# A change to a kernel

A Trainium2 kernel in raw Bass. Each change is traced through the code before it is run; then its result is given, and at the end why.

## The inputs

From the reference program:

~~~python
kernel_name = 'mk_flamingo_gated_d1_seqx_r8_0f966a'
~~~

The reference program's inputs, by name, type and shape:

~~~text
x: float32 [8, 256, 128]
ctx_1024: float32 [8, 64, 128]
g_xattn: float32 [1]
g_ffn: float32 [1]
L0_xattn_Wq: float32 [128, 128]
L0_xattn_Wkv: float32 [128, 256]
L0_xattn_Wout: float32 [128, 128]
L0_xattn_bout: float32 [128]
L0_ffn_Wg: float32 [128, 8]
L0_ffn_bg: float32 [8]
L0_ffn_W1: float32 [8, 128, 512]
L0_ffn_W2: float32 [8, 128, 512]
L0_ffn_W3: float32 [8, 512, 128]
~~~

## The kernel

This version passes the check below. Parts that the changes do not touch are left out, as marked.

~~~python
import concourse.bass as bass
from concourse import mybir
from contextlib import ExitStack
def flamingo_gated_block(nc, x, ctx, g_xattn, g_ffn, wq, wk, wv, wout, bout, wg, bg, w1, w2, w3,
                         slots_dram, answers_dram, out):
    fp32, bf16 = mybir.dt.float32, mybir.dt.bfloat16
    i32, u32 = mybir.dt.int32, mybir.dt.uint32
    ALU = mybir.AluOpType
    ACT = mybir.ActivationFunctionType
    AX = mybir.AxisListType
    B, N, D = x.shape
    M = ctx.shape[1]
# ... lines 13 to 15 left out
    UNITS = 2 * B
    KEYS = M + N
    T = B * N
    TILES = T // 128
    GROUPS = ((0, 1), (1, 1), (2, 2), (4, 2), (6, 2))
    GROUP_OF = [g for g, (_, n) in enumerate(GROUPS) for _ in range(n)]
    STORES = B // 2
    E, _, H = w1.shape
    HC = H // 128
    TOPK = 2
# ... lines 26 to 37 left out
    ROW = D + 2
# ... lines 39 to 43 left out
    with es:
        def sb(name, shape, dt=fp32):
            return es.enter_context(nc.sbuf_tensor(name, shape, dt))
        def sem(name):
            return es.enter_context(nc.semaphore(name))
        PS = es.enter_context(nc.psum_tensor("PS", [128, 8, 512], fp32))
        xs = sb("xs", [128, TILES, D])
# ... lines 51 to 56 left out
        wqs = sb("wqs", [128, D])
        wks = sb("wks", [128, D])
        wvs = sb("wvs", [128, D])
        wos = sb("wos", [128, D])
        bb = sb("bb", [128, D])
        minus = sb("minus", [1, KEYS], bf16)
        wgs = sb("wgs", [128, E])
        bg2 = sb("bg2", [128, 2, E])
# ... lines 65 to 68 left out
        ident = sb("ident", [128, 128])
# ... lines 70 to 76 left out
        iotak = sb("iotak", [128, 4, E], u32)
# ... lines 78 to 83 left out
        mv2 = sb("mv2", [128, 2, 2, 2])
        veps2 = sb("veps2", [128, 2, 2])
        rstd2 = sb("rstd2", [128, 2, 2])
# ... lines 87 to 91 left out
        rows = sb("rows", [128, B, TOPK, 2, ROW])
        lg = sb("lg", [128, 2, E])
        top = sb("top", [128, 2, 8])
        topi = sb("topi", [128, 2, 8], u32)
        oh = sb("oh", [128, 4, E], bf16)
        base = sb("base", [128, 2, E])
        e01 = sb("e01", [128, 2])
        s01 = sb("s01", [128, 2])
        invert2 = sb("invert2", [128, 2])
# ... lines 101 to 106 stand in the diff
        xn = [ptf[:, o + 2 * D * i:o + 2 * D * i + 2 * D].rearrange("p (t d) -> p t d", d=D) for i in range(2)]
        o += 4 * D
        ctxs = ptf[:, o:o + 4 * D].rearrange("p (t d) -> p t d", d=D)
        rowsf = rows[:, :, :, :, :].rearrange("p b k t c -> p (b k t c)")
        rest = [work[:, 0:N + KEYS]] + [rowsf[:, (N + KEYS) * i:(N + KEYS) * (i + 1)] for i in range(B - 1)]
        rq = [v[:, 0:N] for v in rest]
        rk = [v[:, N:N + KEYS] for v in rest]
        att = work[:, 0:4 * D].rearrange("p (a m v c) -> p a m v c", a=2, v=2, m=2 * UP)
        ots = work[:, 2 * N:4 * N].rearrange("p (a n) -> p a n", a=2)
        attT = work[:, 4 * N:5 * N]
        h2t = work[:, 5 * N:6 * N]
        def keys_of(r, g):
            b0, n = GROUPS[g]
            return kst[r, b0 * PAIRS * KEYS:(b0 + n) * PAIRS * KEYS].rearrange("p (g b k) -> p g b k", g=PAIRS, b=n)
        def queries_of(r, g):
            b0, n = GROUPS[g]
# ... lines 123 to 129 left out
        ex = room(E * ST_TILES * ROW).rearrange("p (e s c) -> p e s c", e=E, s=ST_TILES)
# ... lines 131 to 133 left out
        yr = room(2 * ST_TILES * D).rearrange("p (a s d) -> p a s d", a=2, s=ST_TILES)
# ... lines 135 to 142 left out
        def vplaces(p0, p1, b, chunk, n):
            v = vp[p0:p1, (b * 3 + chunk) * 2 * PAIRS * VB:(b * 3 + chunk + n) * 2 * PAIRS * VB]
            return bass.AP(tensor=v.tensor, offset=v.offset,
                           ap=[v.ap[0], [2 * VB, n * PAIRS], [VB + HD + 1, 2], [1, HD]])
        def vones(p0, p1, b, chunk, par, n):
            v = vp[p0:p1, (b * 3 + chunk) * 2 * PAIRS * VB + par * VB + 9 * par + HD:
                   (b * 3 + chunk) * 2 * PAIRS * VB + par * VB + 9 * par + HD + 1]
            return bass.AP(tensor=v.tensor, offset=v.offset,
                           ap=[v.ap[0], [3 * 2 * PAIRS * VB, B - b], [2 * VB, n * PAIRS]])
        w_in = sem("w_in")
        x_in = [sem(f"x_in{g}") for g in range(len(GROUPS))]
# ... lines 154 to 158 left out
        fixed_in = [sem(f"fixed_in{g}") for g in range(len(GROUPS))]
        consts = sem("consts")
# ... lines 161 to 164 left out
        stat = sem("stat")
        eps_added = sem("eps_added")
        rstd_ready = sem("rstd_ready")
# ... lines 168 to 184 left out
        stack_in = [sem(f"stack_in{g}") for g in range(len(GROUPS))]
# ... lines 186 to 198 left out
        att_done = sem("att_done")
# ... lines 200 to 202 left out
        x1_done = sem("x1_done")
        tanh_done = sem("tanh_done")
        h2_ready = sem("h2_ready")
        h2T_ready = sem("h2T_ready")
        h2T_done = sem("h2T_done")
        lg_ready = sem("lg_ready")
        route = sem("route")
        top_ready = sem("top_ready")
        oh_ready = sem("oh_ready")
        e01_done = sem("e01_done")
        pos_ready = sem("pos_ready")
        wts_done = sem("wts_done")
        picked = sem("picked")
# ... lines 216 to 221 stand in the diff
        ex_in = [sem(f"ex_in{e}") for e in range(E)]
        xT_ready = sem("xT_ready")
        xT_done = sem("xT_done")
        h_ready = sem("h_ready")
        gate_done = sem("gate_done")
# ... lines 227 to 229 left out
        yo_ready = sem("yo_ready")
        last_ready = sem("last_ready")
        yr_done = sem("yr_done")
        added = sem("added")
        stored = sem("stored")
# ... lines 235 to 241 stand in the diff
        AT_S1 = -2 * SL
        AT_MAX = -2 * SL + 2
        AT_MT = -SL + 4
        AT_MROW = -SL + 5
        AT_S2 = 0
        AT_EXP = 1
        AT_SEL = (9, 17)
        AT_PV = tuple(SL + 5 + 2 * i for i in range(5))
        AT_OTS = SL + 15
        AT_OT = 2 * SL + 4
        AT_INV = 2 * SL + 5
        AT_NORM = 2 * SL + 6
        AT_ATTT = 2 * SL + 8
        AT_ATTC = 2 * SL + 10
        AT_PROJ = 2 * SL + 12
        AT_X1 = 2 * SL + 14
        AT_STAT = (2 * SL + 15, 3 * SL + 1)
        AT_RSTD = 3 * SL + 1
        AT_TOK = 3 * SL + 6
        AT_H2T = 3 * SL + 8
        AT_H2C = 3 * SL + 10
        AT_LG = 3 * SL + 12
        AT_TOP = (3 * SL + 14, 3 * SL + 15, 4 * SL + 1, 4 * SL + 3)
        AT_E01 = 4 * SL + 2
        AT_WTS = 4 * SL + 6
# ... lines 267 to 289 stand in the diff
        MISC = PS[:, 7, N:2 * N]
# ... lines 291 to 297 stand in the diff
            b = U // 2
            return GROUP_OF[b], b - GROUPS[GROUP_OF[b]][0], UP * (U % 2)
        places = nc.dram_tensor("places", (SLOTS, ROW), fp32, kind="Internal").ap()
        block = es.enter_context(nc.Block())
        def load_q(eng, g, par, r, landed):
            row = 64 * par + HD * r
            b0, n = GROUPS[g]
# ... lines 305 to 308 left out
        def load_k(eng, g, par, r, landed):
            row = 64 * par + HD * r
            b0, n = GROUPS[g]
# ... lines 312 to 336 left out
        def _(sp):
            def load_tokens(g):
                b0, n = GROUPS[g]
                sp.dma_start(xs[:, 2 * b0:2 * (b0 + n), :], x_tiles(x)[:, 2 * b0:2 * (b0 + n), :]).then_inc(x_in[g], 16)
# ... lines 341 to 346 left out
            for s, w in ((gx, g_xattn.partition_broadcast(128)), (gf, g_ffn.partition_broadcast(128)), (wgs, wg),
                         (bg2[:, 0, :], bg.partition_broadcast(128)), (bg2[:, 1, :], bg.partition_broadcast(128)),
# ... lines 349 to 353 left out
            def load_minus(g):
                b0, n = GROUPS[g]
                for par in range(2):
                    mn = minus[:, :]
                    sp.dma_start(kst[64 * par + QROW:64 * par + KROWS, b0 * PAIRS * KEYS:(b0 + n) * PAIRS * KEYS]
                                 .rearrange("p (a k) -> p a k", k=KEYS),
                                 bass.AP(tensor=mn.tensor, offset=mn.offset,
                                         ap=[mn.ap[0], [0, n * PAIRS], [1, KEYS]])).then_inc(fixed_in[g], 16)
            sp.wait_ge(consts, 4)
# ... lines 363 to 382 left out
            def store_tokens(g):
                sp.wait_ge(x1_done, 2 * g + 2)
                sp.dma_start(x_tiles(out)[:, 4 * g:4 * g + 4, :], xs[:, 4 * g:4 * g + 4, :]).then_inc(stored, 16)
# ... lines 386 to 407 left out
            sp.wait_ge(st_ready, 2 * UP * UNITS)
# ... lines 409 to 418 left out
            sp.wait_ge(added, 16 * ST_TILES * E)
        @block.gpsimd
        def _(pool):
            nc.gpsimd.memset(ident[:, :], 0.0).then_inc(consts, 1)
            pool.wait_ge(consts, 1)
            nc.gpsimd.affine_select(out=ident[:, :], in_=ident[:, :], compare_op=ALU.not_equal, fill=1.0, base=0,
                                    pattern=[[-1, 128]], channel_multiplier=1).then_inc(consts, 1)
            nc.gpsimd.memset(half[:, :], -0.5).then_inc(consts, 1)
            nc.gpsimd.memset(minus[:, :], -1.0).then_inc(consts, 1)
            def rstd_of(g):
                b0, n = GROUPS[g]
                t0, t1 = 2 * b0, 2 * (b0 + n)
                pool.wait_ge(stat, 2 * t1)
                nc.gpsimd.tensor_scalar(veps[:, t0:t1], mv[:, t0:t1, 1], 1.0, EPS, ALU.mult, ALU.add
                                        ).then_inc(eps_added, 1)
                pool.wait_ge(eps_added, g + 1)
                nc.gpsimd.tensor_tensor(rstd[:, t0:t1], veps[:, t0:t1], half[:, 0:t1 - t0], ALU.pow
                                        ).then_inc(rstd_ready, 1)
            def third_parts(b):
                pool.wait_ge(q2_done, b + 1)
                nc.gpsimd.tensor_tensor(qp[:, 2, b, :], rq[b], qp[:, 1, b, :], ALU.subtract).then_inc(q3_done, 1)
                pool.wait_ge(k2_done, b + 1)
                nc.gpsimd.tensor_tensor(kp[:, 2, b, :], rk[b], kp[:, 1, b, :], ALU.subtract).then_inc(k3_done, 1)
            rstd_of(0)
            nc.gpsimd.memset(qmask[:, :], 0.0).then_inc(consts, 1)
            nc.gpsimd.memset(ones[:, :], 1.0).then_inc(consts, 1)
            nc.gpsimd.memset(kmask[:, :], BEYOND).then_inc(consts, 1)
            nc.gpsimd.memset(blank[:, :, :], 0.0).then_inc(consts, 1)
            rstd_of(1)
            pool.wait_ge(consts, 8)
            def masks(p0, step):
                qv, kv = qmask[p0:p0 + 64, :], kmask[p0:p0 + 64, :]
                nc.gpsimd.affine_select(out=qv, in_=qv, compare_op=ALU.not_equal, fill=(EVEN, ODD)[step], base=step,
                                        pattern=[[-1, 128]], channel_multiplier=2).then_inc(consts, 1)
                nc.gpsimd.affine_select(out=kv, in_=kv, compare_op=ALU.is_ge, fill=(NEXT, 0.0)[step], base=step - 2,
                                        pattern=[[1, 128]], channel_multiplier=-2).then_inc(consts, 1)
# ... lines 455 to 463 left out
            pool.wait_ge(consts, 10)
            masks(0, 1)
            pool.wait_ge(consts, 12)
            masks(64, 0)
            pool.wait_ge(consts, 14)
            masks(64, 1)
            pool.wait_ge(consts, 16)
# ... lines 471 to 476 left out
            nc.gpsimd.affine_select(out=tri[:, :], in_=ones[:, :], compare_op=ALU.is_ge, fill=0.0, base=0,
                                    pattern=[[1, 128]], channel_multiplier=-1).then_inc(consts, 1)
            nc.gpsimd.iota(iotak[:, :, :].bitcast(i32), pattern=[[0, 4], [1, E]], base=0, channel_multiplier=0
                           ).then_inc(consts, 1)
            nc.gpsimd.memset(invert2[:, :], -1.0).then_inc(consts, 1)
            nc.gpsimd.iota(base[:, 0, :], pattern=[[T, E]], base=-1, channel_multiplier=0,
                           allow_small_or_imprecise_dtypes=True).then_inc(consts, 1)
            nc.gpsimd.memset(lastrow[:, :], 0.0).then_inc(consts, 1)
# ... lines 485 to 490 stand in the diff
            pool.wait_ge(k2_done, B)
            for b in range(2, B):
                third_parts(b)
            pool.wait_ge(q3_done, B)
            pool.wait_ge(k3_done, B)
            nc.gpsimd.iota(rows[:, :, :, :, D:D + 1].rearrange("p b k t c -> p (b k t) c").bitcast(i32),
                           pattern=[[2 * 128, B], [0, TOPK], [128, 2], [0, 1]], base=0,
                           channel_multiplier=1).then_inc(consts, 1)
            pool.wait_ge(small_in, 16 * 10)
            pool.wait_ge(tanh_done, 1)
            nc.gpsimd.tensor_scalar(bb[:, :], bb[:, :], tgx[:, 0:1], None, ALU.mult).then_inc(bias_scaled, 1)
            def add_bias(b):
# ... lines 503 to 506 left out
                xv = xs[:, 2 * b:2 * b + 2, :]
                nc.gpsimd.tensor_tensor(xv, xv, bass.AP(tensor=bv.tensor, offset=bv.offset,
                                                        ap=[bv.ap[0], [0, 2], [1, D]]), ALU.add
                                        ).then_inc(bias_added, 1)
            def clear_slots(e):
                if e == 0:
                    pool.wait_ge(consts, N_CONSTS)
# ... lines 514 to 522 left out
                nc.gpsimd.affine_select(out=mid, in_=mid, compare_op=ALU.is_ge, fill=0.0, base=0,
                                        pattern=[[0, UP], [1, 128]], channel_multiplier=-1).then_inc(sel_done, 1)
            def norm_batch(b):
                pool.wait_ge(stat, S_STAT + 4 * (b + 1))
                nc.gpsimd.tensor_scalar(veps2[:, b % 2, :], mv2[:, b % 2, :, 1], 1.0, EPS, ALU.mult, ALU.add
                                        ).then_inc(eps_added, 1)
# ... lines 529 to 534 stand in the diff
                                                rstd2[:, b % 2, t:t + 1], -1.0, ALU.mult, ALU.mult)
                c.then_inc(rstd_ready, 1)
            def weights(b):
                pool.wait_ge(e01_done, b + 1)
                nc.gpsimd.tensor_scalar(s01[:, :], e01[:, :], 1.0, 1.0, ALU.mult, ALU.add).then_inc(wts_done, 1)
                pool.wait_ge(wts_done, S_WTS * b + 1)
                nc.gpsimd.tensor_tensor(rows[:, b, 0, :, D + 1], s01[:, :], invert2[:, :], ALU.pow).then_inc(wts_done, 1)
                pool.wait_ge(wts_done, S_WTS * b + 2)
                nc.gpsimd.tensor_tensor(rows[:, b, 1, :, D + 1], e01[:, :], rows[:, b, 0, :, D + 1], ALU.mult
                                        ).then_inc(wts_done, 1)
            def send_rows(b, n):
                k, t = n // 2, n % 2
                if n == 0:
# ... lines 548 to 554 stand in the diff
                        ap=dest[:, b % 2, 2 * t + k:2 * t + k + 1], axis=0),
                    in_=rows[:, b, k, t, :], in_offset=None,
                    bounds_check=SLOTS - 1, oob_is_err=False).then_inc(sent[b % 2], 16)
            for tick in range(-1, UNITS + 7):
                for slot in range(SL):
                    if slot == 4 and tick + 1 in BATCHES:
                        add_bias(tick + 1)
                    if slot == 5 and 0 <= tick < E // 2:
                        clear_slots(2 * tick)
                        clear_slots(2 * tick + 1)
# ... lines 565 to 581 stand in the diff
                    pool.wait_ge(stored, 16 * STORES)
                else:
                    pool.wait_ge(added, 16 * ST_TILES * e)
                for s in range(ST_TILES):
                    pool.wait_ge(yr_done, ST_TILES * e + s + 1)
                    n = 128 if s < ST_TILES - 1 else LAST
                    nc.gpsimd.indirect_dma_start(
                        out=tokens, out_offset=bass.IndirectOffsetOnAxis(
                            ap=ex[0:n, e, s, D:D + 1].bitcast(u32), axis=0),
                        in_=yr[0:n, e % 2, s, :], in_offset=None,
                        bounds_check=T - 1, oob_is_err=False, compute_op=ALU.add).then_inc(added, 16)
        @block.scalar
        def _(act):
# ... lines 595 to 597 left out
            act.dma_start(xs[:, 4:8, :], x_tiles(x)[:, 4:8, :]).then_inc(x_in[2], 16)
# ... lines 599 to 602 left out
            nc.scalar.copy(vp[:, v0:].rearrange("p (a c) -> p a c", a=16),
                           bass.AP(tensor=zv.tensor, offset=zv.offset, ap=[zv.ap[0], [0, 16], [1, nz]])
                           ).then_inc(vp_zeroed, 1)
            act.wait_ge(ctxT_ready, 1)
            nc.scalar.copy(hcat[:, :, 0:M], PS[:, 7, :].rearrange("p (b m) -> p b m", m=M)).then_inc(ctxT_done, 1)
            def tokens_turned(b):
                act.wait_ge(tr_ready, b + 1)
                nc.scalar.copy(hcat[:, b, M:KEYS], PS[:, b % 2, 0:N]).then_inc(hT_ready, 1)
            tokens_turned(0)
            tokens_turned(1)
            for b in range(B):
                act.wait_ge(q_ready, b + 1)
                nc.scalar.copy(qp[:, 0, b, :], PS[:, 2 + b % 2, 0:N]).then_inc(q1_done, 1)
                act.wait_ge(k_ready, b + 1)
                nc.scalar.copy(kp[:, 0, b, :], PS[:, 4 + b % 2, 0:KEYS]).then_inc(k1_done, 1)
# ... lines 618 to 620 left out
                v = PS[:, 6 + b % 2, :]
                nc.scalar.copy(vplaces(0, 128, b, 0, 2), v[:, 0:256].rearrange("p (g q d) -> p g q d", q=2, d=HD))
                nc.scalar.copy(vplaces(64, 128, b, 2, 1),
                               PS[64:128, 6 + b % 2, 256:384].rearrange("p (g q d) -> p g q d", q=2, d=HD)
# ... lines 625 to 638 left out
            def exponentials(U, h):
# ... lines 640 to 643 left out
                nc.scalar.activation(pt[:, U % 2, h, :], PS[:, 4 + h % 2, :], ACT.Exp, scale=SCALE
                                     ).then_inc(exp_done, 1)
            def values_out(V):
                act.wait_ge(pv_done, V + 1)
                if V == 0:
                    act.wait_ge(q3_done, B)
                    act.wait_ge(k3_done, B)
                if V >= 2:
                    act.wait_ge(oT_ready, V - 1)
                nc.scalar.copy(ots[:, V % 2, :], O).then_inc(ot_done, 1)
            def attention_out(b):
# ... lines 655 to 657 left out
                nc.scalar.copy(attT, MISC).then_inc(attT_done, 1)
            def tokens_turned_again(b):
                act.wait_ge(h2T_ready, b + 1)
                nc.scalar.copy(h2t, MISC).then_inc(h2T_done, 1)
            def tokens_out(b):
                act.wait_ge(rstd_ready, len(GROUPS) + 2 * b + 2)
                for i in range(2):
                    xv = xs[:, 2 * b + i, :]
                    c = nc.scalar.activation(rows[:, b, :, i, 0:D],
                                             bass.AP(tensor=xv.tensor, offset=xv.offset, ap=[xv.ap[0], [0, TOPK], [1, D]]),
                                             ACT.Identity, scale=rstd2[:, b % 2, i:i + 1],
                                             bias=shift2[:, b % 2, i:i + 1])
                c.then_inc(h2_ready, 1)
# ... lines 671 to 676 left out
                c.then_inc(e01_done, 1)
            for tick in range(-1, UNITS + 7):
                for slot in range(SL):
                    for h in range(2 * UP):
                        if (U := due(tick, slot, AT_EXP + 4 * (h // 2) + h % 2)) in EVERY:
# ... lines 682 to 696 stand in the diff
            def tokens_in(e):
                act.wait_ge(xT_ready, e + 1)
                if e >= 2:
                    act.wait_ge(h_ready, HC * (e - 1))
                nc.scalar.copy(xT[:, e % 2, :], PS[:, e % 2, 0:CAP]).then_inc(xT_done, 1)
            def answers_copied(e):
# ... lines 703 to 705 left out
                nc.scalar.copy(yT, PS[:, 6, 0:CAP]).then_inc(yT_done, 1)
            tokens_in(0)
            for e in range(E):
                for c in range(HC):
# ... lines 710 to 712 left out
                    if c == HC - 1 and e + 1 < E:
# ... lines 714 to 717 left out
                    nc.scalar.activation(gate[:, n % 2, :], PS[:, 2 + n % 2, 0:CAP], ACT.Silu).then_inc(gate_done, 1)
        @block.vector
        def _(dve):
            nc.vector.memset(zeros[:, :], 0.0).then_inc(zeros_set, 1)
            nc.vector.memset(vp[:, 0:B // 2 * VBLKS * VB], 0.0).then_inc(vp_zeroed, 1)
            def stats_of(g):
                b0, n = GROUPS[g]
                t0, t1 = 2 * b0, 2 * (b0 + n)
                dve.wait_ge(x_in[g], 16)
                if g >= 1:
                    dve.wait_ge(stat, 2 * t0)
                for t in range(t0, t1):
                    nc.vector.bn_stats(stats[:, t - t0, :], xs[:, t, :]).then_inc(stat, 1)
                for t in range(t0, t1):
                    dve.wait_ge(stat, t0 + t + 1)
                    nc.vector.bn_aggr(mv[:, t, :], stats[:, t - t0, :]).then_inc(stat, 1)
            def norm_tokens(b):
                dve.wait_ge(rstd_ready, GROUP_OF[b] + 1)
                if b >= 2:
                    dve.wait_ge(tr_ready, b - 1)
                for i in range(2):
                    t = 2 * b + i
                    c = nc.vector.tensor_scalar(xn[b % 2][:, i, :], xs[:, t, :], mv[:, t, 0:1], rstd[:, t:t + 1],
                                                ALU.subtract, ALU.mult)
                c.then_inc(xn_ready, 1)
            def parts(b):
                dve.wait_ge(q1_done, b + 1)
                nc.vector.tensor_tensor(rq[b], PS[:, 2 + b % 2, 0:N], qp[:, 0, b, :], ALU.subtract
                                        ).then_inc(rq_done, 1)
                dve.wait_ge(k1_done, b + 1)
                nc.vector.tensor_tensor(rk[b], PS[:, 4 + b % 2, 0:KEYS], kp[:, 0, b, :], ALU.subtract
# ... lines 749 to 760 left out
            nc.vector.tensor_copy(identb[:, :], ident[:, :]).then_inc(cast, 1)
# ... lines 762 to 768 left out
            def maxima(U, p):
# ... lines 770 to 774 left out
                nc.vector.tensor_reduce(mxb[:, U % 2, 0, :, p], PS[:, a:a + 2, 0:192], axis=AX.X, op=ALU.max)
                nc.vector.tensor_reduce(mxb[:, U % 2, 1, :, p], PS[:, a:a + 2, 192:512], axis=AX.X,
                                        op=ALU.max).then_inc(max_done, 1)
            def invert(V):
                dve.wait_ge(oT_ready, V + 1)
                nc.vector.reciprocal(rec[:, :, :, :], OT[:, :, :, HD:2 * HD + 2:HD + 1]).then_inc(rec_done, 1)
            def normalize(V):
                b = V // 2
                dve.wait_ge(rec_done, V + 1)
                if b >= 2 and V % 2 == 0:
                    dve.wait_ge(attT_ready, b - 1)
                rv = rec[:, :, :, :]
                nc.vector.tensor_tensor(
                    att[:, b % 2, :, V % 2, :].rearrange("p m (q d) -> p m q d", q=2),
                    PS[:, 7, 0:N].rearrange("p (m c) -> p m c", c=VW)[:, :, 0:2 * HD + 2]
                    .rearrange("p m (q d) -> p m q d", q=2)[:, :, :, 0:HD],
                    bass.AP(tensor=rv.tensor, offset=rv.offset, ap=[rv.ap[0], [2, 2 * UP], [1, 2], [0, HD]]),
                    ALU.mult).then_inc(att_done, 1)
            def tokens_norm(b, step):
                base = S_STAT + 4 * b
                if step == 0:
# ... lines 796 to 799 left out
                    v = xs[:, 2 * b:2 * b + 2, :]
                    nc.vector.scalar_tensor_tensor(v, MISC.rearrange("p (t d) -> p t d", t=2), tgx[:, 0:1], v,
                                                   ALU.mult, ALU.add).then_inc(x1_done, 1)
                if step == 1:
                    dve.wait_ge(x1_done, b + 1)
                    for i in range(2):
                        nc.vector.bn_stats(stats[:, i, :], xs[:, 2 * b + i, :]).then_inc(stat, 1)
                if step == 2:
                    for i in range(2):
                        dve.wait_ge(stat, base + i + 1)
# ... lines 810 to 818 stand in the diff
                        dve.wait_ge(e01_done, b)
                    for t in range(2):
                        c = nc.vector.max(top[:, t, :], lg[:, t, :])
                    c.then_inc(top_ready, 1)
                if step == 2:
                    dve.wait_ge(top_ready, b + 1)
                    for t in range(2):
                        c = nc.vector.max_index(topi[:, t, :], top[:, t, :], lg[:, t, :])
                    c.then_inc(route, 1)
                if step == 3:
                    if b == 0:
                        dve.wait_ge(consts, N_CONSTS)
                    dve.wait_ge(route, r + 2)
# ... lines 832 to 834 left out
                    nc.vector.tensor_tensor(oh[:, :, :].rearrange("p (t k) e -> p t k e", k=TOPK),
                                            iotak[:, :, :].rearrange("p (t k) e -> p t k e", k=TOPK),
                                            bass.AP(tensor=iv.tensor, offset=iv.offset,
                                                    ap=[iv.ap[0], [8, 2], [1, TOPK], [0, E]]),
                                            ALU.is_equal).then_inc(oh_ready, 1)
            def destinations(b, step):
                if step == 0:
# ... lines 842 to 844 left out
                    nc.vector.tensor_tensor(ohp[:, :, :].rearrange("p (t k) e -> p t k e", k=TOPK),
                                            bass.AP(tensor=pv.tensor, offset=pv.offset,
                                                    ap=[pv.ap[0], [E, 2], [0, TOPK], [1, E]]),
                                            oh[:, :, :].rearrange("p (t k) e -> p t k e", k=TOPK),
                                            ALU.mult).then_inc(picked, 1)
                    nc.vector.tensor_copy(base[:, (b + 1) % 2, :], pv[:, 1, :]).then_inc(base_ready, 1)
                if step == 1:
                    dve.wait_ge(picked, b + 1)
                    if b >= 2:
# ... lines 854 to 878 stand in the diff
                dve.wait_ge(gate_done, n + 1)
                nc.vector.tensor_tensor(hid[:, e % 2, c, :], PS[:, 4 + n % 2, 0:CAP], gate[:, n % 2, :],
                                        ALU.mult).then_inc(hid_done, 1)
            def weighted(e):
                if e < E - 1:
# ... lines 884 to 886 left out
                for s in range(ST_TILES):
                    n = 128 if s < ST_TILES - 1 else LAST
                    if e == E - 1:
                        dve.wait_ge(last_ready, s + 1)
                    answers = PS[0:n, 7, 128 * s:128 * s + D] if e < E - 1 else PS[0:n, s % 2, 0:D]
                    nc.vector.tensor_scalar(yr[0:n, e % 2, s, :], answers,
                                            ex[0:n, e, s, D + 1:D + 2], tgf[0:n, 0:1], ALU.mult, ALU.mult
                                            ).then_inc(yr_done, 1)
            for e in range(E):
# ... lines 896 to 899 left out
            weighted(E - 1)
        @block.tensor
        def _(pe):
            def transpose(src, n, bank):
                for i in range(n):
                    c = nc.tensor.transpose(PS[:, bank, 128 * i:128 * i + 128], src[:, i, :], ident[:, :])
                return c
# ... lines 907 to 911 left out
            pe.wait_ge(consts, 2)
# ... lines 913 to 918 left out
            for b in range(B):
# ... lines 920 to 922 left out
                nc.tensor.matmul(PS[:, 2 + b % 2, 0:N], wqs[:, :], hcat[:, b, M:KEYS], start=True, stop=True
# ... lines 924 to 926 left out
                nc.tensor.matmul(PS[:, 4 + b % 2, 0:KEYS], wks[:, :], hcat[:, b, :], start=True, stop=True
# ... lines 928 to 930 left out
                for i, k0 in enumerate((0, 128, 192)):
                    c = nc.tensor.matmul(PS[:, 6 + b % 2, 128 * i:128 * i + 128], hcat[:, b, k0:k0 + 128], wvs[:, :],
# ... lines 933 to 936 left out
            def keep_active(bank, n):
                ov = ones[:, :]
                for _ in range(n):
                    nc.tensor.matmul(PS[:, bank, :], ones[:, :],
                                     bass.AP(tensor=ov.tensor, offset=ov.offset, ap=[ov.ap[0], [0, 4], [1, 128]]),
                                     start=True, stop=True)
            def scores(U, p):
# ... lines 944 to 951 left out
                for par in range(2):
                    heads.append((PS[:, a + par, :], slice(64 * par, 64 * par + QROW), slice(64 * par, 64 * par + 64)))
# ... lines 954 to 959 left out
                for bank, _, h in heads:
                    mk = kmask[h, :]
                    dst = bank[:, 64:192]
                    c = nc.tensor.matmul(bass.AP(tensor=dst.tensor, offset=dst.offset,
                                                 ap=[dst.ap[0], [320, 2], [1, 128]]),
                                         qmask[h, :],
                                         bass.AP(tensor=mk.tensor, offset=mk.offset, ap=[mk.ap[0], [0, 2], [1, 128]]),
                                         start=False, stop=True)
                c.then_inc(s_ready, 1)
            def scores_t(U, p, par):
# ... lines 970 to 977 left out
                for k0, (c0, c1, q0) in zip((0, 128, 192), PT_COLS):
                    c = nc.tensor.matmul(PS[:, 4 + par, c0:c1], keys_of(r, gp)[:, g0 + p, i, k0:k0 + 128],
                                         queries_of(r, gp)[:, g0 + p, i, q0:N], start=True, stop=True)
                c.then_inc(st_ready, 1)
            def values(V, step):
                b, g0 = V // 2, UP * (V % 2)
                if step == 0:
                    pe.wait_ge(sel_done, 4 * V + 3)
                if step == 2:
                    pe.wait_ge(sel_done, 4 * V + 4)
                if step == 0:
                    if V >= 1:
                        pe.wait_ge(ot_done, V)
                    pe.wait_ge(mrow_done, min(V + 3, UNITS))
                chunk = step // 2
                c0, c1, q0 = PT_COLS[chunk]
                for par in ((0,), (1,), (0,), (1,), (0, 1))[step]:
                    for j in range(UP):
                        c = nc.tensor.matmul(O[VW * j:VW * j + VW, q0:N], vblock(b, chunk, g0 + j, par),
                                             pt[:, V % 2, 2 * j + par, c0:c1],
                                             start=(chunk == 0 and par == 0), stop=(chunk == 2 and par == 1))
                if step == 4:
# ... lines 1000 to 1011 left out
                                         start=True, stop=True)
                c.then_inc(mT_ready, 1)
            def turn_values(V):
                pe.wait_ge(ot_done, V + 1)
                if V >= 1:
# ... lines 1017 to 1025 stand in the diff
                                            ident[:, :])
                c.then_inc(oT_ready, 1)
            def turn_attention(b):
                pe.wait_ge(att_done, 2 * b + 2)
                for t in range(2):
                    c = nc.tensor.transpose(MISC[:, 128 * t:128 * t + 128],
                                            att[:, b % 2, UP * t:UP * t + UP, :, :].rearrange("p m v c -> p (m v c)"),
                                            ident[:, :])
                c.then_inc(attT_ready, 1)
            def project(b):
                pe.wait_ge(attT_done, b + 1)
                if b == 0:
                    pe.wait_ge(small_in, 16 * 10)
                for t in range(2):
                    c = nc.tensor.matmul(MISC[:, 128 * t:128 * t + 128], attT[:, 128 * t:128 * t + 128], wos[:, :],
# ... lines 1041 to 1055 stand in the diff
                if b == 0:
                    pe.wait_ge(consts, N_CONSTS)
                pe.wait_ge(oh_ready, b + 1)
                if b >= 1:
                    pe.wait_ge(base_ready, b)
                if b < LATE:
                    pe.wait_ge(x1_done, b + 2)
                elif b == LATE:
                    pe.wait_ge(max_done, UP * UNITS)
# ... lines 1065 to 1073 left out
            pe.wait_ge(consts, 16)
            pe.wait_ge(cast, 1)
            pe.wait_ge(v_done, B - 1)
            keep_active(6, 6)
            pe.wait_ge(rq_done, B)
            pe.wait_ge(rk_done, B)
            for tick in range(-2, UNITS + 7):
                for slot in range(SL):
                    for p in range(UP):
                        if (U := due(tick, slot, AT_S2 + 4 * p)) in EVERY:
                            scores_t(U, p, 0)
                        if p == 1 and (U := due(tick, slot, AT_MT)) in EVERY:
                            maxima_t(U)
                        if (U := due(tick, slot, AT_S1 + 4 * p)) in EVERY:
                            scores(U, p)
                        if (U := due(tick, slot, AT_S2 + 4 * p)) in EVERY:
                            scores_t(U, p, 1)
                    if tick <= 0 and slot % 4 == 0:
                        if tick == -2 and slot == 0:
                            pe.wait_ge(v_done, B)
                        keep_active(7, 2)
# ... lines 1095 to 1115 stand in the diff
            keep_active(1, 10)
            pe.wait_ge(halfway, 2)
            keep_active(1, 12)
            def turn(e):
                pe.wait_ge(ex_in[e], 32)
                if e >= 2:
                    pe.wait_ge(xT_done, e - 1)
                for s in range(ST_TILES):
                    n = 128 if s < ST_TILES - 1 else LAST
                    c = nc.tensor.transpose(PS[:, e % 2, 128 * s:128 * s + n], ex[0:n, e, s, 0:D], ident[0:n, 0:n])
                c.then_inc(xT_ready, 1)
            def up(e, c):
# ... lines 1128 to 1133 left out
                nc.tensor.matmul(PS[:, 2 + n % 2, 0:CAP], w1s[:, e % 2, 128 * c:128 * c + 128], xT[:, e % 2, :],
                                 start=True, stop=True)
                nc.tensor.matmul(PS[:, 4 + n % 2, 0:CAP], w2s[:, e % 2, 128 * c:128 * c + 128], xT[:, e % 2, :],
                                 start=True, stop=True).then_inc(h_ready, 1)
            def down(e):
# ... lines 1139 to 1142 left out
                for c in range(HC):
                    m = nc.tensor.matmul(PS[:, 6, 0:CAP], w3s[:, e % 2, c, :], hid[:, e % 2, c, :],
                                         start=(c == 0), stop=(c == HC - 1))
                m.then_inc(yT_ready, 1)
            def turn_back(e):
# ... lines 1148 to 1150 left out
                for s in range(ST_TILES):
                    n = 128 if s < ST_TILES - 1 else LAST
                    m = nc.tensor.transpose(PS[0:n, 7, 128 * s:128 * s + D], yT[:, 128 * s:128 * s + n], ident[:, :])
                m.then_inc(yo_ready, 1)
            def down_last():
                e = E - 1
                pe.wait_ge(w3_in[e % 2], 16 * (e // 2 + 1))
                pe.wait_ge(hid_done, HC * (e + 1))
                for s in range(ST_TILES):
# ... lines 1160 to 1162 left out
                    for c in range(HC):
                        m = nc.tensor.matmul(PS[0:n, s % 2, 0:D], hid[:, e % 2, c, 128 * s:128 * s + n],
# ... lines 1165 to 1168 left out
            for e in range(E):
                for c in range(1, HC):
                    if c == HC - 1 and e + 1 < E:
# ... lines 1172 to 1175 left out
                if e + 1 < E:
# ... lines 1177 to 1207 left out
~~~

## The check

Each version is built for the chip and then run in the instruction-level simulator with its race detector on. The run must end, and the outputs must be finite and agree with the reference within bounds. A version can fail by a data race, a semaphore race, a deadlock, NaN or inf, wrong values, a read of memory that it has not written, or a refusal by the build. The simulator fills memory that was never written with NaN and refuses most reads of bytes that still belong to an earlier tile.

## Change 1, to the kernel above

~~~diff
--- before.py
+++ after.py
@@ -101,6 +101,8 @@
         ohp = sb("ohp", [128, 4, E])
         dest = sb("dest", [128, 2, 4], u32)
         pace = sb("pace", [128, 2])
+        less1 = sb("less1", [128, 128])
+        wsum = sb("wsum", [128, E])
         ptf = pt[:, 1, :, :].rearrange("p b c -> p (b c)")
         hcat = ptf[:, 0:B * KEYS].rearrange("p (b k) -> p b k", k=KEYS)
         o = B * KEYS
@@ -216,6 +218,10 @@
         base_ready = sem("base_ready")
         dest_ready = sem("dest_ready")
         halfway = sem("halfway")
+        sums_ready = sem("sums_ready")
+        sums_done = sem("sums_done")
+        centred = sem("centred")
+        last_rows = sem("last_rows")
         sent = [sem(f"sent{i}") for i in range(2)]
         wx_in = [sem(f"wx_in{i}") for i in range(2)]
         w3_in = [sem(f"w3_in{i}") for i in range(2)]
@@ -235,7 +241,7 @@
         S_ROUTE = 2
         S_WTS = 3
         S_STAT = 2 * TILES
-        N_CONSTS = 24
+        N_CONSTS = 25
         EVERY, BATCHES = range(UNITS), range(B)
         SL = 16
         BY_ACT = 4
@@ -267,23 +273,42 @@
         AT_POS = 5 * SL + 1
         AT_DEST = (5 * SL + 2, 5 * SL + 3)
         AT_SENT = (5 * SL + 6, 5 * SL + 8, 5 * SL + 14, 5 * SL + 22)
-        LATE = B - 2
-        LATE_POS = 4 * SL + 5
-        LATE_DEST = (4 * SL + 7, 4 * SL + 8)
-        LATE_SENT = ((4 * SL + 9, 4 * SL + 10, 4 * SL + 20, 4 * SL + 21),
-                     (4 * SL + 9, 4 * SL + 10, 4 * SL + 11, 4 * SL + 12))
+        LATE, RAW = B - 3, B - 2
+        T15, T16, T17, T18 = (SL * (UNITS + i) for i in range(-1, 3))
+        END_PV = ((T16,), (T16 + 1,), (T16 + 2,), (T16 + 4,), (T16 + 4,))
+        END_OTS = (T16 + 5,)
+        END_OT = (T16 + 3, T16 + 7)
+        END_INV = (T16 + 4, T16 + 8)
+        END_NORM = (T16 + 5, T16 + 9)
+        END_ATTT = (T16 + 13,)
+        END_ATTC = (T16 + 14,)
+        END_PROJ = (T16 + 15,)
+        END_X1 = (T17,)
+        END_STAT = ((T17 + 1,), (T17 + 2,))
+        END_RSTD = (T17 + 3,)
+        END_TOK = (T16 + 8, None)
+        END_ROWS = T17 + 13
+        END_H2T = (T15 + 15, T17 + 2)
+        END_H2C = (T16 + 1, T17 + 4)
+        END_LG = (T16 + 2, T17 + 6)
+        END_TOP = ((T16 + 7, T17 + 8), (T16 + 7, T17 + 9), (T16 + 10, T17 + 10), (T16 + 10, T17 + 11))
+        END_E01 = (T16 + 11, T17 + 12)
+        END_WTS = (T16 + 13, T17 + 14)
+        END_POS = (T15 + 5, T16 + 12, T17 + 13)
+        END_DEST = ((T15 + 7, T16 + 13, T17 + 14), (T15 + 8, T16 + 14, T17 + 15))
+        END_SENT = ((T15 + 8, T16 + 14, T18), (T15 + 8, T16 + 14, T18), (T15 + 12, T16 + 15, T18 + 1),
+                    (T16 + 3, T17 + 4, T18 + 1))
         def due(tick, slot, at):
             n = SL * tick + slot - at
             return n // SL if n % SL == 0 else None
-        def batch_due(tick, slot, at, late_at=None):
+        def at_end(tick, slot, end, n):
+            return [n - len(end) + i for i, at in enumerate(end) if at == SL * tick + slot]
+        def units_due(tick, slot, at, end=()):
             U = due(tick, slot, at)
-            if U in EVERY and U % 2 and (late_at is None or U // 2 < LATE):
-                return U // 2
-            if late_at is not None:
-                U = due(tick, slot, late_at)
-                if U in EVERY and U % 2 and U // 2 >= LATE:
-                    return U // 2
-            return None
+            return [V for V in (U,) if V in range(UNITS - len(end))] + at_end(tick, slot, end, UNITS)
+        def batches_due(tick, slot, at, end=()):
+            U = due(tick, slot, at)
+            return [V // 2 for V in (U,) if V in range(2 * (B - len(end))) and V % 2] + at_end(tick, slot, end, B)
         O = PS[:, 6, 0:N]
         MT = PS[0:2 * UP, 6, N:2 * N]
         OT = PS[:, 7, 0:N].rearrange("p (t j c) -> p t j c", t=2, j=UP)
@@ -291,7 +316,11 @@
         LOGITS = PS[:, 7, 0:2 * E].rearrange("p (t e) -> p t e", e=E)
         POS = PS[:, 7, 2 * E:4 * E].rearrange("p (t e) -> p t e", e=E)
         POS_LATE = PS[:, 0, 0:2 * E].rearrange("p (t e) -> p t e", e=E)
+        LOGITS_LATE = PS[:, 0, 2 * E:4 * E].rearrange("p (t e) -> p t e", e=E)
+        SUMS = PS[:, 0, 4 * E:5 * E]
         PT_COLS = ((64, 320, 0), (320, 512, 64), (0, 64, 192))
+        def logits_at(b):
+            return LOGITS_LATE if b >= RAW else LOGITS
         def positions_at(b):
             return POS_LATE if b >= LATE else POS
         def place(U):
@@ -485,6 +514,7 @@
             pool.wait_ge(consts, 21)
             nc.gpsimd.affine_select(out=lastrow[:, :], in_=lastrow[:, :], compare_op=ALU.not_equal, fill=1.0,
                                     base=-127, pattern=[[0, 128]], channel_multiplier=1).then_inc(consts, 1)
+            nc.gpsimd.memset(less1[:, :], -1.0).then_inc(consts, 1)
             nc.gpsimd.iota(blank[:, :, D:D + 1].bitcast(i32), pattern=[[0, CLEAR], [0, 1]], base=NEVER,
                            channel_multiplier=0).then_inc(consts, 1)
             pool.wait_ge(rk_done, B)
@@ -529,6 +559,8 @@
                 pool.wait_ge(eps_added, len(GROUPS) + b + 1)
                 nc.gpsimd.tensor_tensor(rstd2[:, b % 2, :], veps2[:, b % 2, :], half[:, 0:2], ALU.pow
                                         ).then_inc(rstd_ready, 1)
+                if b == B - 1:
+                    return
                 pool.wait_ge(rstd_ready, len(GROUPS) + 2 * b + 1)
                 for t in range(2):
                     c = nc.gpsimd.tensor_scalar(shift2[:, b % 2, t:t + 1], mv2[:, b % 2, t, 0:1],
@@ -548,7 +580,10 @@
                     if b == 0:
                         pool.wait_ge(dram_zero, 16 * E)
                     pool.wait_ge(dest_ready, b + 1)
-                    pool.wait_ge(h2_ready, b + 1)
+                    if b < B - 1:
+                        pool.wait_ge(h2_ready, b + 1)
+                    else:
+                        pool.wait_ge(last_rows, 1)
                     pool.wait_ge(wts_done, S_WTS * (b + 1))
                 nc.gpsimd.indirect_dma_start(
                     out=places, out_offset=bass.IndirectOffsetOnAxis(
@@ -565,17 +600,15 @@
                     for i in range(2):
                         if (U := due(tick, slot, AT_SEL[i])) in EVERY:
                             select(U, i)
-                    if (b := batch_due(tick, slot, AT_RSTD)) in BATCHES:
+                    for b in batches_due(tick, slot, AT_RSTD, END_RSTD):
                         norm_batch(b)
-                    if (b := batch_due(tick, slot, AT_WTS)) in BATCHES:
+                    for b in batches_due(tick, slot, AT_WTS, END_WTS):
                         weights(b)
                     for n in range(4):
-                        for late in LATE_SENT:
-                            b = batch_due(tick, slot, AT_SENT[n], late[n])
-                            if b in BATCHES and LATE_SENT[max(b - LATE, 0)] is late:
-                                send_rows(b, n)
-                                if b == B - 1 and n % 2:
-                                    nc.gpsimd.memset(pace[:, n // 2:n // 2 + 1], 0.0).then_inc(halfway, 1)
+                        for b in batches_due(tick, slot, AT_SENT[n], END_SENT[n]):
+                            send_rows(b, n)
+                            if b == B - 1 and n % 2:
+                                nc.gpsimd.memset(pace[:, n // 2:n // 2 + 1], 0.0).then_inc(halfway, 1)
             tokens = out.rearrange("b n d -> (b n) d")
             for e in range(E):
                 if e == 0:
@@ -682,15 +715,15 @@
                             exponentials(U, h)
                     if (U := due(tick, slot, AT_MROW)) in EVERY:
                         maxima_row(U)
-                    if (U := due(tick, slot, AT_OTS)) in EVERY:
+                    for U in units_due(tick, slot, AT_OTS, END_OTS):
                         values_out(U)
-                    if (b := batch_due(tick, slot, AT_ATTC)) in BATCHES:
+                    for b in batches_due(tick, slot, AT_ATTC, END_ATTC):
                         attention_out(b)
-                    if (b := batch_due(tick, slot, AT_TOK)) in BATCHES:
+                    for b in batches_due(tick, slot, AT_TOK, END_TOK):
                         tokens_out(b)
-                    if (b := batch_due(tick, slot, AT_H2C)) in BATCHES:
+                    for b in batches_due(tick, slot, AT_H2C, END_H2C):
                         tokens_turned_again(b)
-                    if (b := batch_due(tick, slot, AT_E01)) in BATCHES:
+                    for b in batches_due(tick, slot, AT_E01, END_E01):
                         second_exponentials(b)
                         if b == B - 1:
                             nc.scalar.activation(gate[:, 0, 0:1], tgf[:, :], ACT.Silu)
@@ -810,9 +843,23 @@
                         nc.vector.bn_aggr(mv2[:, b % 2, i, :], stats[:, i, :]).then_inc(stat, 1)
             def top_two(b, step):
                 r = S_ROUTE * b
-                if step == 0:
+                if step == 0 and b < RAW:
                     dve.wait_ge(lg_ready, b + 1)
                     nc.vector.tensor_tensor(lg[:, :, :], LOGITS, bg2[:, :, :], ALU.add).then_inc(route, 1)
+                if step == 0 and b >= RAW:
+                    dve.wait_ge(lg_ready, b + 1)
+                    dve.wait_ge(sums_done, 1)
+                    dve.wait_ge(stat, S_STAT + 4 * (b + 1))
+                    for t in range(2):
+                        c = nc.vector.scalar_tensor_tensor(lg[:, t, :], wsum[:, :], mv2[:, b % 2, t, 0:1],
+                                                           LOGITS_LATE[:, t, :], ALU.mult, ALU.add)
+                    c.then_inc(centred, 1)
+                    dve.wait_ge(centred, b - RAW + 1)
+                    dve.wait_ge(rstd_ready, len(GROUPS) + 2 * b + 1)
+                    for t in range(2):
+                        c = nc.vector.scalar_tensor_tensor(lg[:, t, :], lg[:, t, :], rstd2[:, b % 2, t:t + 1],
+                                                           bg2[:, t, :], ALU.mult, ALU.add)
+                    c.then_inc(route, 1)
                 if step == 1:
                     dve.wait_ge(route, r + 1)
                     if b >= 1:
@@ -854,25 +901,40 @@
                         dve.wait_ge(sent[b % 2], 16 * 4 * (b // 2))
                     nc.vector.tensor_reduce(dest[:, b % 2, :], ohp[:, :, :], axis=AX.X, op=ALU.max
                                             ).then_inc(dest_ready, 1)
+            def last_tokens():
+                b = B - 1
+                dve.wait_ge(rstd_ready, len(GROUPS) + 2 * b + 1)
+                for i in range(2):
+                    xv = xs[:, 2 * b + i, :]
+                    c = nc.vector.tensor_scalar(rows[:, b, :, i, 0:D],
+                                                bass.AP(tensor=xv.tensor, offset=xv.offset,
+                                                        ap=[xv.ap[0], [0, TOPK], [1, D]]),
+                                                mv2[:, b % 2, i, 0:1], rstd2[:, b % 2, i:i + 1], ALU.subtract, ALU.mult)
+                c.then_inc(last_rows, 1)
             for tick in range(-2, UNITS + 7):
                 for slot in range(SL):
                     for p in range(UP):
                         if (U := due(tick, slot, AT_MAX + 4 * p)) in EVERY:
                             maxima(U, p)
-                    if (U := due(tick, slot, AT_INV)) in EVERY:
+                    if SL * tick + slot == T15:
+                        dve.wait_ge(sums_ready, 1)
+                        nc.vector.tensor_copy(wsum[:, :], SUMS).then_inc(sums_done, 1)
+                    for U in units_due(tick, slot, AT_INV, END_INV):
                         invert(U)
-                    if (U := due(tick, slot, AT_NORM)) in EVERY:
+                    for U in units_due(tick, slot, AT_NORM, END_NORM):
                         normalize(U)
-                    if (b := batch_due(tick, slot, AT_X1)) in BATCHES:
+                    for b in batches_due(tick, slot, AT_X1, END_X1):
                         tokens_norm(b, 0)
                     for step in range(2):
-                        if (b := batch_due(tick, slot, AT_STAT[step])) in BATCHES:
+                        for b in batches_due(tick, slot, AT_STAT[step], END_STAT[step]):
                             tokens_norm(b, step + 1)
                     for step in range(4):
-                        if (b := batch_due(tick, slot, AT_TOP[step])) in BATCHES:
+                        for b in batches_due(tick, slot, AT_TOP[step], END_TOP[step]):
                             top_two(b, step)
+                    if SL * tick + slot == END_ROWS:
+                        last_tokens()
                     for step in range(2):
-                        if (b := batch_due(tick, slot, AT_DEST[step], LATE_DEST[step])) in BATCHES:
+                        for b in batches_due(tick, slot, AT_DEST[step], END_DEST[step]):
                             destinations(b, step)
             def gated(e, c):
                 n = HC * e + c
@@ -1017,9 +1079,9 @@
                     pe.wait_ge(att_done, V)
                 if V % 2 == 0 and V >= 2:
                     pe.wait_ge(x1_done, V // 2)
-                if V % 2 == 0 and V >= 4:
+                if V % 2 == 0 and 2 <= V // 2 < LATE + 2:
                     pe.wait_ge(base_ready, V // 2 - 1)
-                if V % 2 and V >= 3:
+                if V % 2 and 1 <= V // 2 < RAW + 1:
                     pe.wait_ge(route, S_ROUTE * ((V - 3) // 2) + 1)
                 for t in range(2):
                     c = nc.tensor.transpose(PS[:, 7, 128 * t:128 * t + 128], ots[:, V % 2, 128 * t:128 * t + 128],
@@ -1041,15 +1103,22 @@
                                          start=True, stop=True)
                 c.then_inc(y_ready, 1)
             def turn_tokens(b):
-                pe.wait_ge(h2_ready, b + 1)
-                pe.wait_ge(att_done, min(2 * b + 3, UNITS))
+                if b < RAW:
+                    pe.wait_ge(h2_ready, b + 1)
+                    pe.wait_ge(att_done, 2 * b + 3)
+                else:
+                    pe.wait_ge(x1_done, b + 1)
                 for t in range(2):
-                    c = nc.tensor.transpose(MISC[:, 128 * t:128 * t + 128], rows[:, b, 0, t, 0:D], ident[:, :])
+                    tokens = rows[:, b, 0, t, 0:D] if b < RAW else xs[:, 2 * b + t, :]
+                    c = nc.tensor.transpose(MISC[:, 128 * t:128 * t + 128], tokens, ident[:, :])
                 c.then_inc(h2T_ready, 1)
             def logits(b):
                 pe.wait_ge(h2T_done, b + 1)
+                if b >= RAW:
+                    pe.wait_ge(route, S_ROUTE * (b - 1) + 1)
+                    pe.wait_ge(base_ready, b)
                 for t in range(2):
-                    c = nc.tensor.matmul(LOGITS[:, t, :], h2t[:, 128 * t:128 * t + 128], wgs[:, :],
+                    c = nc.tensor.matmul(logits_at(b)[:, t, :], h2t[:, 128 * t:128 * t + 128], wgs[:, :],
                                          start=True, stop=True)
                 c.then_inc(lg_ready, 1)
             def positions(b):
@@ -1095,21 +1164,24 @@
                     if UNITS - 2 <= tick < UNITS + 3 and slot % 4 == 0:
                         if tick == UNITS - 2 and slot == 0:
                             pe.wait_ge(max_done, UP * UNITS)
-                        keep_active(1, 2)
+                        if SL * tick + slot != T16 + 4:
+                            keep_active(1, 2)
+                        if tick == UNITS - 2 and slot == 0:
+                            nc.tensor.matmul(SUMS, less1[:, :], wgs[:, :], start=True, stop=True).then_inc(sums_ready, 1)
                     for step in range(5):
-                        if (V := due(tick, slot, AT_PV[step])) in EVERY:
+                        for V in units_due(tick, slot, AT_PV[step], END_PV[step]):
                             values(V, step)
-                    if (V := due(tick, slot, AT_OT)) in EVERY:
+                    for V in units_due(tick, slot, AT_OT, END_OT):
                         turn_values(V)
-                    if (b := batch_due(tick, slot, AT_ATTT)) in BATCHES:
+                    for b in batches_due(tick, slot, AT_ATTT, END_ATTT):
                         turn_attention(b)
-                    if (b := batch_due(tick, slot, AT_PROJ)) in BATCHES:
+                    for b in batches_due(tick, slot, AT_PROJ, END_PROJ):
                         project(b)
-                    if (b := batch_due(tick, slot, AT_H2T)) in BATCHES:
+                    for b in batches_due(tick, slot, AT_H2T, END_H2T):
                         turn_tokens(b)
-                    if (b := batch_due(tick, slot, AT_LG)) in BATCHES:
+                    for b in batches_due(tick, slot, AT_LG, END_LG):
                         logits(b)
-                    if (b := batch_due(tick, slot, AT_POS, LATE_POS)) in BATCHES:
+                    for b in batches_due(tick, slot, AT_POS, END_POS):
                         positions(b)
             keep_active(1, 12)
             pe.wait_ge(halfway, 1)
~~~

### Trace

1. Hunks in order.
 - `less1`, `wsum`: new fp32 SBUF tensors, 512 + 4E bytes per partition.
 - Semaphores `sums_ready`, `sums_done`, `centred`, `last_rows`.
 - `N_CONSTS` 24 to 25.
 - `LATE` = 5, `RAW` = 6; END_* tables; `units_due`, `batches_due`.
 - `LOGITS_LATE`, `SUMS`: bank 0, columns 2E:5E.
 - Pool: `less1` memset; `norm_batch(7)` returns early; `send_rows(7)` waits `last_rows`; loops follow the tables.
 - ACT: loops follow the tables.
 - DVE: `top_two` step 0 for b >= 6, `last_tokens`, the `wsum` copy.
 - PE: waits in `turn_values`, `turn_tokens`, `logits`; the SUMS matmul; loops.

2. Constants. GROUPS sums to B = 8, so UNITS = 16; T15..T18 = 240, 256, 272, 288. With UP = 4, four p trips a unit bring `max_done` to UP * UNITS. On Pool, after the wait for 21: `lastrow` 22, `less1` 23, `blank` iota 24, `rows` iota 25. This agrees with N_CONSTS.

3. Do the helpers drop or repeat a batch? `range(2 * (B - len(end)))` with three END_POS entries leaves b 0..4 regular, and `at_end` gives 5, 6, 7 at 245, 268, 285. END_TOK gives b=6 at 264 and `None`, so batch 7 never reaches `tokens_out`. END_OT gives V=14 at 259 and V=15 at 263. END_SENT gives b=5 at 248, 248, 252, 259; b=6 at 270, 270, 271, 276; b=7 at 288, 288, 289, 289. Every n=0, which carries the waits, is first in its batch. b=4 ends at 144+102 = 246. Nothing repeats, and the order on each queue holds.

4. SUMS at slot 224: who wrote `less1` and `wgs`, and who still reads bank 0? `positions(0)` at slot 97 waited for all 25 consts on PE; earlier `logits` calls already use `wgs`. `pe.wait_ge(max_done, UP * UNITS)` stands directly before, so every `maxima` read is over. Scores of U=15 end at 220. The neighbouring `keep_active` writes bank 1. The operands are fp32 [128,128] and [128,E], the output [128,E]: legal.

5. Can `positions(5)` at 245 hit the DVE read of SUMS? The copy is at 240 after `sums_ready`. `positions(5)` waits `oh_ready` 6, from `top_two(5, 3)` at 243, later in the FIFO of DVE. The read is over.

6. Bank 0 afterwards, since the PSUM page makes a same-bank access by two engines an error at any columns.
 - `logits(6)` at 258 waits `base_ready` 6: both POS_LATE reads of `destinations(5, 0)` are done.
 - DVE reads LOGITS_LATE(6) at 263. `positions(6)` waits `oh_ready` 7, from 266.
 - `destinations(6, 0)` reads at 269. `logits(7)` at 278 waits `base_ready` 7 and `route` 13.
 - `top_two(7, 0)` reads at 280. `positions(7)` at 285 waits `oh_ready` 8.
 Each PE write is fenced from the read before it. The groups follow one another on PE, so a `start=True` clearing the bits of the bank loses no open sum among the printed ones.

7. Bank 7 with the changed waits. `positions(4)` at 225 is the last one there; its DVE read is awaited by `turn_values(12)` (V//2 = 6 < 7, `base_ready` 5). `logits(5)` at 236 is the last one there; `turn_values(13)` at 244 waits `route` 2*5+1 = 11. So V=14 and V=15 need neither.

8. `turn_tokens(6)` at 255 lost `att_done` 15: does it collide? It now precedes `turn_values(14)` at 259. OT of V=13 was read by `att_done` 14, which `turn_attention(6)` awaited at 248. MISC was read by x1(6), awaited through `x1_done` 7. ACT then copies MISC; `logits(6)` waits `h2T_done` 7 on PE before `turn_values(14)` writes the bank. For b=7, `turn_attention(7)` waited `att_done` 16 and `x1_done` 8 covers the rest. No overlap is left.

9. `h2t`: ACT rewrites it for batch 6 after `h2T_ready` 7, which PE posts after `logits(5)`; for batch 7 after 8, posted after `logits(6)`. Ordered.

10. The value computed: SUMS is minus the column sums of `wgs`. First op: `wsum*mean + x·Wg`; second: `* rstd + bg2`. This equals the logits of the centred and scaled row, as the old path gave through `shift2`. The first op has one PSUM tensor, the second none; pointer scalars are fp32. The in-place second op waits `centred` 1 or 2. `mv2` is ready by `stat` 32+4(b+1), `rstd2` by 5+2b+1 = 18 and 20; the early return stops at 20, and no printed wait asks for 21.

11. Does DVE overwrite `mv2[:, 1]` at 274 while Pool reads batch 5? Pool's `shift2` of batch 5 makes `rstd_ready` 17; DVE waited for 18 in `top_two(6, 0)`. Does Pool overwrite `rstd2[:, 1]` while ACT reads it? `send_rows(5, 0)` waited `h2_ready` 6 on Pool. Batch 6 on side 0 is covered by `send_rows(4, 0)` at 230.

12. `last_tokens` writes `rows[:, 7]` columns 0:D on a new engine. Older bytes there were `rq`/`rk`, last read by Pool's `third_parts`; Pool itself waited `q3_done` and `k3_done` B long before posting `rstd_ready` 20, which DVE awaits. Columns D and D+1 are Pool's and disjoint. `(x-mean)*rstd` matches the old form. The indirect DMA waits `last_rows` 1, and for the weights 3*8.

13. `dest` reuse: `destinations(7, 1)` waits `sent[1]` 192; batches 1, 3 and 5 supply 4*16 each, the last at 259, and batch 7 cannot send before `dest_ready` 8. So no other increments meet the wait.

14. Deadlock, near the crowded slots. PE at 256 `values(15, 0)` waits `sel_done` 63, supplied by Pool's `select` at 249 and 257. Before that Pool waits `dest_ready` 6 (DVE 248), which needs `pos_ready` 6 (PE 245). PE 263 waits ACT 261 and DVE 261. DVE `normalize(15)` at 265 needs PE 263; PE 268 needs DVE 266. ACT 264 needs Pool's norm at 257, which needs DVE 257; ACT 267 needs DVE 266. DVE 263 needs PE 258 and Pool 257. Pool 269 needs ACT 267; DVE 272 needs PE 271, PE 274 needs DVE 272, Pool 275 needs DVE 274, DVE 280 needs PE 278 and Pool 275, ACT 284 needs DVE 281, Pool 286 needs ACT 284, Pool 288 needs DVE 287. A slot may point slightly later in another engine (PE 256 to Pool 257), but no chain returns.

15. `ots`, `att`, `top`: V=15 writes side 1 after `oT_ready` 14; `normalize(14)` waits `attT_ready` 6; `max` for batch 6 waits `e01_done` 6, and for 7 waits 7. All are supplied earlier.

16. The left-out lines in `destinations`, `second_exponentials` and the expert loads are not printed; nothing visible conflicts with them. The space total cannot be formed, and the growth is about half a KiB. Four more semaphores stay modest against the 256 on the core, of which some are reserved.

17. Weighing: no fault was found. The riskiest new access is the shared bank 0 (SUMS, LOGITS_LATE, POS_LATE), closed by `pe.wait_ge(base_ready, b)` in `logits` and by `pe.wait_ge(oh_ready, b + 1)` in `positions`. The forecast is that the version passes; the remaining doubt lies in the left-out waits.

Verdict before the run: it passes the check (chance of passing: 83 in 100).

### Result

The version passed the check. It also gave the right result on a Trainium2 chip.

## Why change 1 passed

A near version failed with a data race:

~~~text
PsumBankConflict: PSUM bank conflict (core 0): PE WRITE(PS) and the earlier Activation READ(PS) both use PSUM bank 7, partitions 0-31, and nothing orders them: the earlier instruction is Activation instruction #258 and engine PE is only synchronized with Activation instructions through #257.
Prior Instruction I-1522 : ACT TensorCopy wait:S[h2T_ready]>=7 out=[dt.float32@work_set+1280:[[1728, 128], [1, 256]]] in=[dt.float32@PS_set+3840:[[4096, 128], [1, 256]]]  update:S[h2T_done]++1
[cut]
~~~

From that version to this one:

~~~diff
--- before.py
+++ after.py
@@ -276,9 +276,9 @@
         LATE, RAW = B - 3, B - 2
         T15, T16, T17, T18 = (SL * (UNITS + i) for i in range(-1, 3))
-        END_PV = ((T16,), (T16 + 1,), (T16 + 2,), (T16 + 3,), (T16 + 3,))
+        END_PV = ((T16,), (T16 + 1,), (T16 + 2,), (T16 + 4,), (T16 + 4,))
         END_OTS = (T16 + 5,)
-        END_OT = (T16 + 2, T16 + 7)
-        END_INV = (T16 + 3, T16 + 8)
-        END_NORM = (T16 + 4, T16 + 9)
+        END_OT = (T16 + 3, T16 + 7)
+        END_INV = (T16 + 4, T16 + 8)
+        END_NORM = (T16 + 5, T16 + 9)
         END_ATTT = (T16 + 13,)
         END_ATTC = (T16 + 14,)
@@ -850,4 +850,5 @@
                     dve.wait_ge(lg_ready, b + 1)
                     dve.wait_ge(sums_done, 1)
+                    dve.wait_ge(stat, S_STAT + 4 * (b + 1))
                     for t in range(2):
                         c = nc.vector.scalar_tensor_tensor(lg[:, t, :], wsum[:, :], mv2[:, b % 2, t, 0:1],
@@ -1114,5 +1115,5 @@
             def logits(b):
                 pe.wait_ge(h2T_done, b + 1)
-                if b == B - 1:
+                if b >= RAW:
                     pe.wait_ge(route, S_ROUTE * (b - 1) + 1)
                     pe.wait_ge(base_ready, b)
~~~

The weak place is bank 7 at the end. ACT copies the turned tokens of batch 6 with `nc.scalar.copy(h2t, MISC).then_inc(h2T_done, 1)`, and PE soon writes the other half of that bank in `turn_values(14)`, which itself has no wait on `h2T_done`. What orders them is the wait `pe.wait_ge(h2T_done, b + 1)` in `logits(6)`, earlier on PE's queue. With T16 = 256, `END_LG` puts `logits(6)` at slot 258 and `END_OT` puts `turn_values(14)` at 259.

The near version had `END_OT = (T16 + 2, T16 + 7)`, so both fell in slot 258. Within a slot the PE loop reaches `turn_values` before `logits`, so the write preceded the wait. The message fits: I-1522 waits `h2T_ready` for 7, so it is batch 6, and it reads PS at 3840 = 7*512 + 256, which is MISC. PE was synchronized only through #257, and the copy is #258. The PE write is not named; it is likely the first transpose of `turn_values(14)`.

The message applies the rule by bank and partitions, not by column, and the PSUM page agrees: two engines on one bank and quadrant collide even at disjoint columns. The chip run of the passing version was right; no chip run of the near version is shown.

The trace in hindsight. The forecast was right. Step 8 decided it: "`logits(6)` waits `h2T_done` 7 on PE before `turn_values(14)` writes the bank" is exactly the order that the near version lacked. The recounted slots agree: 255 for `turn_tokens(6)`, 258 for `logits(6)`, 259 for `turn_values(14)`. One detail of step 14 does not hold together: it ties ACT 267 to DVE 266 (steps 2 and 3 of `top_two(6)`) but ACT 284 to DVE 281 (step 1 of `top_two(7)`), though both are the same call of `second_exponentials`; read like the second, the first would be DVE 263. Either source stands earlier, so the conclusion is unchanged.

Step 17 ranked bank 0 as riskiest, while the near run failed in bank 7, which step 8 had closed. Step 16 left open the hidden parts of `destinations`, `second_exponentials` and the expert loads, and step 14's `sel_done` count and ACT 267 rest partly on unprinted lines; the passing run settles these for the simulated schedule.

To carry over. When end slots are moved by hand, check for every write to a shared PSUM bank that the wait covering the other engine's last read stands earlier on the writer's queue, counting the order of calls inside one slot.
